# A change to a kernel

A Trainium2 kernel in raw Bass. Each change is traced through the code before it is run; then its result is given, and at the end why.

## The inputs

From the reference program:

~~~python
kernel_name = 'mk_macaron_d1_jaxref_r4_01ad4f'
~~~

The reference program's inputs, by name, type and shape:

~~~text
L0_attn_hidden_states: float32 [2, 2048, 256]
L0_attn_Wq: float32 [512, 256]
L0_attn_bq: float32 [512]
L0_attn_Wk: float32 [512, 256]
L0_attn_bk: float32 [512]
L0_attn_Wv: float32 [512, 256]
L0_attn_bv: float32 [512]
L0_attn_Wo: float32 [256, 512]
L0_attn_bo: float32 [256]
L0_ffn_w_gate: float32 [704, 256]
L0_ffn_w_up: float32 [704, 256]
L0_ffn_w_down: float32 [256, 704]
~~~

## The kernel

This version passes the check below. Parts that the changes do not touch are left out, as marked.

~~~python
from contextlib import ExitStack
import numpy as np
import concourse.bass as bass
from concourse import mybir
F32 = mybir.dt.float32
F32R = mybir.dt.float32r
ALU = mybir.AluOpType
ACT = mybir.ActivationFunctionType
AX_X = mybir.AxisListType.X
P = 128
BLOCK = 16
SIX = 6.0
# ... lines 13 to 18 left out
def macaron_kernel(nc, x_in, wq, bq, wk, bk, wv, bv, wo, bo, w_gate, w_up, w_down, out):
    T, D = x_in.shape
    I = w_gate.shape[0]
    E = wq.shape[0]
    B = 2
    S = T // B
    NT = T // P
    NS = S // P
    KD = D // P
    KE = E // P
    G = 2 * I
# ... lines 30 to 33 left out
    HK = I // P
    HR = I - HK * P
    NG = S // 512
    QT = 4
    NQ = NT // QT
    HQ = NQ // B
    CH = NS
# ... lines 41 to 43 left out
    NL = D + 2
    ROOT = float(np.sqrt(D))
    SCALE = 1.0 / float(np.sqrt(D))
    LEAD = 4
# ... lines 48 to 51 left out
    with ctx:
        def sb(name, shape, dt=F32, at=ctx):
            return at.enter_context(nc.sbuf_tensor(name, shape, dt))
# ... lines 55 to 66 left out
        nv = sb("nv", [P, KD, NL + D], F32R)
# ... lines 68 to 72 left out
        nmean = sb("nmean", [P, NT])
# ... lines 74 to 120 left out
        k_hi = sb("k_hi", [P, KD, S], F32R, at=att)
        k_lo = sb("k_lo", [P, KD, S], F32R, at=att)
        q_hi = sb("q_hi", [P, KD, QT * P], F32R, at=att)
        q_lo = sb("q_lo", [P, KD, QT * P], F32R, at=att)
        top = sb("top", [P, QT * P], at=att)
        plain = ExitStack()
        s_ring = sb("s_ring", [P, RING, QT * P], at=plain)
        plain.close()
        sb("slots_ahead_of_xk", [P, RING - 4, QT * P], at=plain)
        xk = sb("xk", [P, NS, D], at=plain)
        plain.close()
        sb("slots_ahead_of_xn", [P, RING - 2, QT * P], at=plain)
# ... lines 133 to 139 stand in the diff
        xv = sb("xv", [P, NS, 2 * D], F32R, at=att)
        m2 = sb("m2", [P, QT], at=att)
        mr = sb("mr", [P, QT], at=att)
# ... lines 143 to 147 left out
        bank_b = ps("bank_b", [P, 512])
# ... lines 149 to 154 left out
        dn = bank_b[:, 0:D]
# ... lines 156 to 158 left out
        woT_bank = (bank_b[:], bank2[:, 0, :])
        nv_bank = bank_b[:]
# ... lines 161 to 170 left out
        wc = {k: sem("w_" + k) for k in ("amax", "up", "neg", "inv", "y", "y_pool", "abs", "rnd", "grid", "q", "T", "hi",
                                         "sub", "lo")}
        aw = {k: sem("aw_" + k) for k in ("bcast", "bk", "row", "row_s", "woT", "woT_s", "m", "m_hi", "m_sub", "m_lo", "nv", "nv_hi",
# ... lines 174 to 185 left out
        T_done, hi_done, sub_done, lo_done = sem("T_done"), sem("hi_done"), sem("sub_done"), sem("lo_done")
        vector_lo, late_hi, late_lo = sem("vector_lo"), sem("late_hi"), sem("late_lo")
        dn_done, down_done, x_new, x_last = sem("dn_done"), sem("down_done"), sem("x_new"), sem("x_last")
# ... lines 189 to 192 left out
        xt_done, xvhi_done, xvlo_done, ones_set = sem("xt_done"), sem("xvhi_done"), sem("xvlo_done"), sem("ones_set")
        last_set, half_done, ahi_done, alo_done = sem("last_set"), sem("half_done"), sem("ahi_done"), sem("alo_done")
        asub_done, proj_done = sem("asub_done"), sem("proj_done")
        q_done, qhi_done, qlo_done, xb_done = sem("q_done"), sem("qhi_done"), sem("qlo_done"), sem("xb_done")
        s_done, evac_done, top_done, topT_done, m_done = (sem("s_done"), sem("evac_done"), sem("top_done"),
# ... lines 198 to 201 left out
        phi_done, plo_done, pv_done, ri_done, x_att = (sem("phi_done"), sem("plo_done"), sem("pv_done"),
                                                       sem("ri_done"), sem("x_att"))
# ... lines 204 to 223 left out
        def product_lowers(f, k):
            whole = sum(by_product(0, j) for j in range(-LEAD, NT)) if f else 0
            return whole + sum(by_product(f, j) for j in range(-LEAD, k + 1))
        def whole(f, k):
# ... lines 228 to 247 left out
        def vector_lowers(f, k):
            whole = sum(by_vector(0, j) for j in range(NT)) if f else 0
            return whole + sum(by_vector(f, j) for j in range(k + 1))
# ... lines 251 to 254 left out
        def yabs_of(f, k, lo, hi):
            return yabs_sb[:, lo:hi] if early(k) or f and (at(k, 0) or at(k, 1)) else yabs[:, lo:hi]
# ... lines 257 to 259 left out
            return (bank5[:, 3:5, :], bank2[:], bank5[:, 2:4, :], bank2[:])[g]
        def query_bank(n, e):
            if e == 0:
# ... lines 263 to 268 stand in the diff
        def sums_slot(m):
            if m == HQ - 1:
                return (CH * HQ + 12) % RING
            return (CH * NQ if m >= NQ - 2 else CH * (m + 2) + 2) % RING
        def sums_hi(m, kd):
            return p_lo[:, sums_slot(m) + kd, :]
        def sums_lo(m, kd):
            return p_lo[:, sums_slot(m) + KD + kd, :]
        def out_bank(m, a):
            if m == NQ - 1:
                return (bank_b[:], bank5[:, 3, :], bank5[:, 4, :], bank5[:, 3, :])[a]
            return (bank2[:, 0, :], bank_b[:])[a % 2]
        def score_buf(n, c):
            return s_ring[:, (CH * n + c) % RING, :]
        def lower_buf(n, c):
            return p_lo[:, (CH * n + c) % RING, :]
        def upper_buf(n, c):
# ... lines 286 to 291 stand in the diff
            return isinstance(c, int) and c == value
        def part(c):
            return 0 if hidden(c) else I, Z if ahead(c) else I
        def weight_groups():
            for j in range(0, GT, 4):
                tiles = range(j, min(j + 4, GT))
                cols = slice(j * P, (tiles[-1] + 1) * P)
# ... lines 299 to 309 left out
        def group_bank(n, hi_dst):
            if n < G1:
                return (bank4[:, 0, :], bank4[:, 1, :], bank_b[:])[n % 3][:, 0:hi_dst.shape[1]]
# ... lines 313 to 353 left out
        def _(pool):
# ... lines 355 to 426 left out
            def value_weights_less_last():
                pool.wait_ge(wv_in, 16)
                nc.gpsimd.tensor_tensor(out=wv_d[:], in0=wv_s[:], in1=wv_s[:, :, D - 1:D].to_broadcast([P, KE, D]),
                                        op=ALU.subtract).then_inc(aw["wv_d"], 1)
# ... lines 431 to 434 left out
            def ffn_step(f):
                def residual(t, par):
                    pool.wait_ge(down_done, (NT - 1) * f + t + 1)
# ... lines 438 to 444 left out
                def scaled_by_pool(k):
                    lo = 0 if whole(f, k) else I
# ... lines 447 to 509 left out
            def p_lower(n, c):
                pool.wait_ge(phi_done, CH * n + c + 1)
                nc.gpsimd.tensor_tensor(out=lower_buf(n, c), in0=score_buf(n, c), in1=upper_buf(n, c).bitcast(F32),
                                        op=ALU.subtract).then_inc(plo_done, 1)
            def add_bias(t):
# ... lines 515 to 520 left out
                nc.gpsimd.tensor_tensor(out=x[:, t, :], in0=x[:, t, :], in1=bias_row[:],
                                        op=ALU.add).then_inc(xb_done, 1)
            def keys_normalised(g):
                pool.wait_ge(o_nmr, NG + g + 1)
                if g:
                    pool.wait_ge(kT_done, NG + g)
                else:
                    pool.wait_ge(pv_done, CH * (HQ - 2) + 12)
                for a in range(4):
                    t = NS + 4 * g + a
# ... lines 531 to 553 stand in the diff
                    if n != HQ and c in (5, 7, 9, 11):
                        add_bias(QT * (n - 1) + (c - 5) // 2)
                    if n == HQ - 1 and c == 14:
                        keys_normalised(0)
                    if n == NQ - 1 and c == 3:
                        inverse_std(n - 3)
                if n == HQ:
                    for a in range(QT):
                        add_bias(QT * (n - 1) + a)
                    for g in range(NG):
                        sum_inputs_normalised(g)
                if n == 1:
                    output_std(NG * B - 1)
                if n == HQ - 1:
                    keys_normalised(1)
                if 3 <= n < NQ - 1:
                    inverse_std(n - 3)
            p_lower(NQ - 1, 0)
            second_ffn(-5, 1)
            for c in range(1, 4):
                p_lower(NQ - 1, c)
# ... lines 575 to 600 left out
        def _(dve):
# ... lines 602 to 638 left out
            def weight_grid(i):
# ... lines 640 to 650 left out
                nc.vector.scalar_tensor_tensor(out=wgrid[:, i % 2, :], in0=wabs_i, scalar=ROUND, in1=wrnd[:],
                                               op0=ALU.max, op1=ALU.subtract).then_inc(wc["grid"], 1)
# ... lines 653 to 666 left out
            def ffn_step(f):
# ... lines 668 to 674 left out
                def scales(k, par):
                    lo, hi = part(k)
# ... lines 677 to 697 left out
                def to_grid(k):
                    lo, hi = part(k)
# ... lines 700 to 709 left out
                    nc.vector.scalar_tensor_tensor(out=grid[:, lo:hi], in0=abs_k, scalar=ROUND,
                                                   in1=rounded[:, lo:hi], op0=ALU.max,
                                                   op1=ALU.subtract).then_inc(grid_done, 1)
                def scaled(k):
                    lo, hi = part(k)
# ... lines 715 to 753 left out
                def lower(k, par):
# ... lines 755 to 759 left out
                    nc.vector.tensor_tensor(out=T_hi[HR:P, par, HK + KD, :], in0=bank[HR:P, HK + KD, :],
                                            in1=T_hi[HR:P, par, HK + KD, :].bitcast(F32),
                                            op=ALU.subtract).then_inc(vector_lo, 1)
                def lower_late(k, par):
                    bank = T_bank(k).rearrange("p a (n t) -> p (a n) t", t=P)
                    dve.wait_ge(late_hi, 2 * f + k - NT + 3)
                    nc.vector.tensor_tensor(out=T_lo[:, par, 0:4, :], in0=bank[:, 0:4, :],
                                            in1=T_hi[:, par, 0:4, :].bitcast(F32),
                                            op=ALU.subtract).then_inc(late_lo, 1)
# ... lines 769 to 771 left out
                    nc.vector.tensor_tensor(out=T_hi[HR:P, par, HK + KD, :], in0=bank[HR:P, HK + KD, :],
                                            in1=T_hi[HR:P, par, HK + KD, :].bitcast(F32),
                                            op=ALU.subtract).then_inc(late_lo, 1)
# ... lines 775 to 824 left out
            def keys_lower(b, g):
                dve.wait_ge(khi_done, b * NG + (g + 1))
                cols = slice(g * 512, (g + 1) * 512)
                nc.vector.tensor_tensor(out=k_lo[:, :, cols], in0=keys_bank(b, g), in1=k_hi[:, :, cols].bitcast(F32),
                                        op=ALU.subtract).then_inc(klo_done, 1)
            def queries_lower(n, e):
                dve.wait_ge(qhi_done, KD * n + e + 1)
# ... lines 832 to 842 stand in the diff
                if kd == 0:
                    dve.wait_ge(pv_done, CH * m + 15)
                nc.vector.tensor_tensor(out=sums_lo(m, kd), in0=sum_bank[:, kd, :],
                                        in1=sums_hi(m, kd).bitcast(F32), op=ALU.subtract).then_inc(alo_done, 1)
# ... lines 847 to 853 stand in the diff
                    other = score_buf(n, 0)
# ... lines 855 to 862 stand in the diff
            def shift_of(n):
                r = r_all[:, QT * n:QT * (n + 1)]
                dve.wait_ge(m_done, n + 1)
# ... lines 866 to 870 left out
                nc.vector.tensor_tensor(out=shift[:], in0=mr[:], in1=r, op=ALU.subtract).then_inc(sh_done, 1)
            def shifted(n, c):
                dve.wait_ge(spread_done, n + 1)
                dve.wait_ge(evac_done, CH * n + c + 1)
                p = score_buf(n, c)
                nc.vector.tensor_tensor(out=p, in0=p, in1=shift_bank, op=ALU.subtract).then_inc(diff_done, 1)
            def inverse_sum(n, a):
                dve.wait_ge(proj_done, QT * n + a + 1)
                nc.vector.reciprocal(rinv[:, a:a + 1], out_bank(n, a)[:, D + 1:D + 2]).then_inc(ri_done, 1)
            def new_x(n, a):
                t = QT * n + a
                dve.wait_ge(ri_done, t + 1)
                nc.vector.scalar_tensor_tensor(out=x[:, t, :], in0=out_bank(n, a)[:, 0:D], scalar=rinv[:, a:a + 1],
                                               in1=x[:, t, :], op0=ALU.mult, op1=ALU.add).then_inc(x_att, 1)
            def finish(n, *which):
                if which[0] == 0:
                    if n:
                        dve.wait_ge(x_att, QT * n)
                    dve.wait_ge(xb_done, QT * (n + 1))
                inverse_sum(n, which[0])
                for a in which[1:]:
# ... lines 892 to 897 stand in the diff
                for a in range(2 if g == NG - 1 else 4):
                    t = NS + 4 * g + a
                    nc.vector.tensor_scalar(out=xn[:, a, :], in0=x[:, t, :], scalar1=nmean[:, t:t + 1],
# ... lines 901 to 908 left out
            keys_lower(0, 1)
            dve.wait_ge(x_new, NT - 1)
            dve.wait_ge(aw["rows_s"], 2)
# ... lines 912 to 920 stand in the diff
                    maximum(n - 1)
                    shift_of(n - 1)
# ... lines 923 to 931 left out
                    finish(n - 2, 0, 1)
# ... lines 933 to 936 left out
                    finish(n - 2, 2, 3)
# ... lines 938 to 946 left out
                    for c in range(8):
                        running_top(n, c)
                        if c + 12 < CH:
                            shifted(n - 1, c + 12)
                    sums_lower(n - 1, 0)
# ... lines 952 to 965 stand in the diff
                queries_lower(n, 0)
                maximum(n - 1)
                shift_of(n - 1)
# ... lines 969 to 976 stand in the diff
                    sums_lower(n - 2, 0)
                    sums_lower(n - 2, 1)
                    running_top(n, 0)
                    running_top(n, 1)
                    shifted(n - 1, 3)
                    finish(n - 2, 0, 1)
                    shifted(n - 1, 4)
                    finish(n - 2, 2, 3)
                    ahead_by, done = 3, 2
                for c in range(done, CH):
                    running_top(n, c)
# ... lines 988 to 994 left out
            n = NQ - 1
# ... lines 996 to 1011 left out
            finish(n - 1, 2, 3)
# ... lines 1013 to 1029 left out
            to_grid(0)
            scaled(1)
            second_product(2)
# ... lines 1033 to 1040 stand in the diff
        def _(act):
            act.wait_ge(half_set, 1)
            nc.scalar.activation(warm[:], mhalf[:, 0:1], ACT.Silu)
            act.wait_ge(ident_done, 1)
            nc.scalar.activation(neg_ident[:], ident[:], ACT.Copy, scale=-1.0).then_inc(neg_set, 1)
            nc.scalar.activation(nv[:, KD - 1, D:NL], ident[:, P - 2:P], ACT.Copy).then_inc(last_set, 1)
            def upper_group(n):
                _, hi_dst, lo_dst, _ = groups[n]
                act.wait_ge(wc["T"], n + 1)
                nc.scalar.activation(hi_dst, group_bank(n, hi_dst), ACT.Copy).then_inc(wc["hi"], 1)
            def lower_group(n):
                _, hi_dst, lo_dst, _ = groups[n]
                act.wait_ge(wc["sub"], n + 1)
                nc.scalar.activation(lo_dst, group_bank(n, hi_dst), ACT.Copy).then_inc(wc["lo"], 1)
# ... lines 1055 to 1097 left out
            def nv_upper():
                act.wait_ge(aw["nv"], KD)
# ... lines 1100 to 1143 left out
            def keys_upper(b, g):
                act.wait_ge(kT_done, b * NG + (g + 1))
                if b:
                    act.wait_ge(s_done, CH * HQ)
# ... lines 1148 to 1153 left out
            def keys_normalised_rest():
                act.wait_ge(o_nmr, 2 * NG)
                act.wait_ge(kT_done, 2 * NG - 1)
# ... lines 1157 to 1160 left out
            def sums_upper(m, kd):
                if kd == 0:
                    act.wait_ge(half_done, m + 1)
                    act.wait_ge(pv_done, CH * m + 14)
                else:
                    act.wait_ge(pv_done, CH * (m + 1))
                if m == NQ - 1:
                    act.wait_ge(proj_done, QT * m)
                nc.scalar.activation(sums_hi(m, kd), sum_bank[:, kd, :], ACT.Copy).then_inc(ahi_done, 1)
            def sums_rest(m, kd):
                act.wait_ge(asub_done, kd + 1)
                nc.scalar.activation(sums_lo(m, kd), sum_bank[:, kd, :], ACT.Copy).then_inc(alo_done, 1)
            def new_statistics(t):
                act.wait_ge(x_att, t + 1 if t < NT - QT else NT)
                statistics(t, NT + t)
            def ffn_step(f):
                def absolute(k):
                    lo, hi = part(k)
                    if last(k):
                        act.wait_ge(y_done, scaled_apart(f, k))
                        nc.scalar.activation(silu[:], z[:, lo:hi], ACT.Abs, scale=ROUND).then_inc(abs_done, 1)
# ... lines 1182 to 1185 left out
                    if f and at(k, 2):
                        act.wait_ge(x_att, NT)
                    if f == 0 and at(k, 0):
                        act.wait_ge(aw["row_s"], 1)
                    nc.scalar.activation(yabs_of(f, k, lo, hi), y[:, lo:hi], ACT.Abs, scale=ROUND).then_inc(abs_done, 1)
                def down_out(t, par):
# ... lines 1192 to 1194 left out
                    nc.scalar.activation(down[:, par, :], dn, ACT.Copy, scale=0.5).then_inc(down_done, 1)
# ... lines 1196 to 1347 left out
            def queries_upper(n):
                if n:
                    act.wait_ge(s_done, CH * n)
                for e in range(KD):
                    act.wait_ge(q_done, KD * n + e + 1)
                    nc.scalar.activation(q_hi[:, e, :], query_bank(n, e), ACT.Identity, bias=bqk[:, e:e + 1],
                                         scale=1.0).then_inc(qhi_done, 1)
            def sum_inputs_upper(b, g):
# ... lines 1356 to 1362 stand in the diff
                nc.scalar.activation(xv[:, 4 * g:4 * g + 4, 0:D - 1], of[:, :, 0:D - 1], ACT.Copy).then_inc(xvhi_done, 1)
            def evacuate(n, c):
                g = CH * n + c
                act.wait_ge(s_done, g + 1)
                if g >= RING:
                    act.wait_ge(pv_done, g - RING + 1)
                if n == HQ and c < 2:
                    act.wait_ge(kT_done, B * NG)
                if n % HQ != 1 and n >= 2 and c == 2:
                    act.wait_ge(proj_done, QT * (n - 1))
                if n == HQ and c == 12:
# ... lines 1374 to 1379 stand in the diff
                p = score_buf(n, c)
                nc.scalar.activation(p, p, ACT.Exp, scale=SCALE).then_inc(exp_done, 1)
            def p_upper(n, c):
                g = CH * n + c
                act.wait_ge(exp_done, g + 1)
                if g >= PR:
                    act.wait_ge(pv_done, g - PR + 1)
                else:
                    act.wait_ge(kT_done, NG)
                    act.wait_ge(xvlo_done, NG)
                nc.scalar.activation(upper_buf(n, c), score_buf(n, c), ACT.Copy).then_inc(phi_done, 1)
# ... lines 1391 to 1393 left out
            for edge, value in ((D, 1.0), (2 * D, 0.0)):
                nc.scalar.activation(xv[:, :, edge - 1:edge], mhalf[:, 0:NS].unsqueeze(2), ACT.Copy,
                                     scale=-2.0 * value).then_inc(ones_set, 1)
            bias_rows()
            sum_inputs_upper(0, 0)
# ... lines 1399 to 1411 left out
            for n in range(1, NQ):
                if n == HQ:
# ... lines 1414 to 1429 left out
                    p_upper(n - 1, 6)
                    keys_normalised_rest()
                    exponential(n - 1, 7)
                    p_upper(n - 1, 7)
                    keys_upper(1, 3)
                    for c in range(8, 10):
                        exponential(n - 1, c)
                        p_upper(n - 1, c)
                    for c in range(8):
                        if c + 10 < CH:
                            exponential(n - 1, c + 10)
                            p_upper(n - 1, c + 10)
                        evacuate(n, c)
                        if c in (3, 6):
                            new_statistics(QT * (n - 2) + c // 3 - 1)
                    sums_upper(n - 1, 0)
                    sums_upper(n - 1, 1)
                    evacuate(n, 8)
                    sum_inputs_upper(1, 0)
# ... lines 1449 to 1466 stand in the diff
                    exponential(n - 1, 1)
                    evacuate(n, 0)
                    sums_upper(n - 2, 0)
                    sums_upper(n - 2, 1)
                    p_upper(n - 1, 1)
                    evacuate(n, 1)
                for c in range(0 if n % HQ == 1 else 2, CH):
                    if n == NQ - 1 and c >= 9:
                        evacuate(n, c)
# ... lines 1476 to 1488 stand in the diff
            normalise(0)
            p_upper(n - 1, CH - 1)
            exponential(n, 0)
            absolute(-4)
            p_upper(n, 0)
            normalise(1)
            sums_upper(n - 1, 0)
            exponential(n, 1)
            sums_upper(n - 1, 1)
            p_upper(n, 1)
            for c in range(2, 4):
                exponential(n, c)
                p_upper(n, c)
# ... lines 1502 to 1505 left out
            for c in range(4, 9):
                exponential(n, c)
                p_upper(n, c)
# ... lines 1509 to 1538 left out
        def _(pe):
            def transpose(dst, src):
                return nc.tensor.transpose(dst, src, ident[:])
            def transpose_to(dst, src, first):
                return nc.tensor.matmul(dst, lhsT=src, rhs=ident[:], is_transpose=True, start=first, stop=True,
                                        skip_group_check=True)
# ... lines 1545 to 1558 left out
            def key_query_lower():
                pe.wait_ge(aw["m_hi"], 1)
                nc.tensor.matmul(m_bank, lhsT=neg_ident[:], rhs=m_hi[:].rearrange("p a d -> p (a d)"), start=False,
                                 stop=True, skip_group_check=True).then_inc(aw["m_sub"], 1)
# ... lines 1563 to 1569 left out
            def query_bias():
# ... lines 1571 to 1573 left out
                for n, col in enumerate(cols):
                    last = nc.tensor.matmul(bq_sum[:, n:n + 1], lhsT=col, rhs=one, start=n == 0, stop=True,
                                            skip_group_check=True)
# ... lines 1577 to 1584 left out
            def value_output_product(dt):
# ... lines 1586 to 1588 left out
                product(nv_bank[:, dt * D:(dt + 1) * D], wv_d[:, :, dt * P:(dt + 1) * P], woT,
                        dt == 0).then_inc(aw["nv"], 1)
            def value_output_lower():
                pe.wait_ge(aw["nv_hi"], 1)
                nc.tensor.matmul(nv_bank.rearrange("p (a d) -> p a d", d=D), lhsT=neg_ident[:], rhs=nv[:, :, 0:D],
                                 start=False, stop=True, skip_group_check=True).then_inc(aw["nv_sub"], 1)
# ... lines 1595 to 1599 left out
            def weight_lower(n):
                _, hi_dst, _, _ = groups[n]
                pe.wait_ge(wc["hi"], n + 1)
                nc.tensor.matmul(group_bank(n, hi_dst), lhsT=neg_ident[:], rhs=hi_dst, start=False, stop=True,
                                 skip_group_check=True).then_inc(wc["sub"], 1)
# ... lines 1605 to 1607 left out
            def transpose_group(n):
                srcs, hi_dst, _, pieces = groups[n]
                pe.wait_ge(wc["q"], pieces)
                if n < G1:
                    if n >= 3:
                        pe.wait_ge(wc["lo"], n - 2)
# ... lines 1614 to 1617 left out
                elif n == G1 + 2:
                    pe.wait_ge(wc["lo"], n - 1)
# ... lines 1620 to 1626 left out
            def gate_up(par, part):
                lo, hi = ((0, 512), (512, 1024), (1024, G))[part]
                terms = [(T, kd, w) for kd in range(KD)
# ... lines 1630 to 1637 left out
            def project_down_first(par, dn):
                terms = [(k, half) for k in range(HK) for half in (0, D)]
# ... lines 1640 to 1642 left out
            def project_down_rest(par, dn):
                terms = [(T_hi, HK + KD, HK, half) for half in (0, D)] + [(T_lo, k, k, 0) for k in range(HK)]
# ... lines 1645 to 1648 left out
            def transpose_chain(f, c):
# ... lines 1650 to 1654 left out
                for m, (n, col) in enumerate(cols):
# ... lines 1656 to 1658 left out
            def chain_lower(f, c, par):
                pe.wait_ge(hi_done, number(f, c))
                if hidden(c):
                    for bank in range(2):
                        last = nc.tensor.matmul(bank2[:, bank, :], lhsT=neg_ident[:],
                                                rhs=T_hi[:, par, 4 * bank:4 * bank + 4, :],
                                                start=False, stop=True, skip_group_check=True)
                else:
                    last = nc.tensor.matmul(bank2[:, 1, P:3 * P], lhsT=neg_ident[:],
                                            rhs=T_hi[:, par, HK:HK + KD, :],
                                            start=False, stop=True, skip_group_check=True)
                last.then_inc(sub_done, 1)
            def sums_subtracted(m, kd):
                pe.wait_ge(ahi_done, KD * m + kd + 1)
# ... lines 1673 to 1696 stand in the diff
                else:
                    pe.wait_ge(lo_done, product_lowers(f, k))
            def ffn_step(f):
                def step(c, par):
# ... lines 1701 to 1713 left out
                    if extra and c == 0:
                        transpose_group(G1 + 2)
                        pe.wait_ge(wc["lo"], G1 + 2)
                    if f and c == 0:
                        for kd in range(KD):
                            sums_subtracted(NQ - 1, kd)
                        pe.wait_ge(x_att, NT - QT)
# ... lines 1721 to 1732 left out
                    if f and c == 0:
                        project(NQ - 1, 0, 1, 2)
# ... lines 1735 to 1742 left out
                        weight_lower(G1 + 1)
                    if gated and c >= 0:
                        gate_up(1 - par, 2)
                    if hidden(c):
                        if f and c == 0:
                            project(NQ - 1, 3)
                        if f or c:
                            pe.wait_ge(down_done, (NT - 1) * f + c)
                        else:
                            pe.wait_ge(wc["lo"], len(groups))
                        pe.wait_ge(hi_done, number(f, c))
                        project_down_first(par, dn)
# ... lines 1755 to 1766 left out
                def down_late(par, dn):
                    pe.wait_ge(late_hi, 2 * f + par + 1)
                    if par == 0:
                        pe.wait_ge(down_done, (NT - 1) * f + NT - 2)
# ... lines 1771 to 1776 left out
                def down_late_rest(par, dn):
                    terms = [(T_lo, k, k, 0) for k in range(HK)] + [(T_hi, HK + KD, HK, half) for half in (0, D)]
# ... lines 1779 to 1824 left out
            pe.wait_ge(wc["lo"], G1)
# ... lines 1826 to 1835 left out
            rounds(0, -2)
            def queries(n, *halves):
                b, g = n // HQ, n % HQ
# ... lines 1839 to 1846 stand in the diff
                terms = [(m, kk, kd) for kd in range(KD)
                         for m, kk in ((m_hi, k_hi), (m_hi, k_lo), (m_lo, k_hi))]
                for e in halves or range(KD):
                    if n == 0 and e == 1:
                        pe.wait_ge(x_last, 1)
                    for i, (m, kk, kd) in enumerate(terms):
# ... lines 1853 to 1876 stand in the diff
                    last = transpose_to(top_bank(n)[:, a * P:(a + 1) * P], top[:, a * P:(a + 1) * P], a == 0)
                last.then_inc(topT_done, 1)
            def spread_shift(n):
                pe.wait_ge(sh_done, n + 1)
                if n:
                    pe.wait_ge(diff_done, CH * n)
                else:
                    pe.wait_ge(klo_done, NG)
                for a in range(QT):
                    last = transpose_to(shift_bank[:, a * P:(a + 1) * P],
                                        shift[:, a:a + 1].to_broadcast([P, P]), a == 0)
                last.then_inc(spread_done, 1)
            def weighted_half(n, c, kd, *parts):
                cols = slice(kd * P, (kd + 1) * P)
                for first in parts:
                    of, p = ((cols, upper_buf(n, c)), (slice(D + kd * P, D + (kd + 1) * P), upper_buf(n, c)),
                             (cols, lower_buf(n, c)))[first]
                    last = nc.tensor.matmul(sum_bank[:, kd, :], lhsT=xv[:, c, of], rhs=p,
                                            start=c == 0 and first == 0, stop=c == CH - 1 and first == 2,
                                            skip_group_check=True)
                if 2 in parts:
                    if kd:
                        last.then_inc(pv_done, 1)
                    elif c == CH - 1:
                        last.then_inc(half_done, 1)
            def wait_weighted(n, c):
                pe.wait_ge(phi_done, CH * n + c + 1)
                if n == 0 and c == 0:
                    pe.wait_ge(xvlo_done, NG)
                    pe.wait_ge(ones_set, 2)
                if n == HQ and c % 4 == 0:
                    pe.wait_ge(xvlo_done, NG + c // 4 + 1)
            def weighted_sum(n, c):
                wait_weighted(n, c)
                for kd in range(KD):
                    if c == 0 and n:
                        pe.wait_ge(alo_done, KD * (n - 1) + kd + 1)
# ... lines 1914 to 1932 left out
            scores(0, 0)
            pe.wait_ge(aw["rows_s"], 2)
            transpose_keys(0, 2)
            scores(0, 1)
            pe.wait_ge(klo_done, 2)
            transpose_keys(0, 3)
            for c in range(2, CH):
                scores(0, c)
# ... lines 1941 to 1953 stand in the diff
                            if c == 0:
                                project(n - 2, 2, 3)
                    for c in range(7):
                        scores(n, c)
                        weighted_sum(n - 1, c + 8)
                    scores(n, 7)
                    weighted_last(n - 1)
                    scores(n, 8)
                    project(n - 1, 0, 1)
                    scores(n, 9)
                    project(n - 1, 2, 3)
                    for c in range(10, CH):
                        scores(n, c)
# ... lines 1967 to 1978 stand in the diff
                            summed += 1
                    elif c == 0:
                        weighted_last(n - 2)
                    elif c == 1:
# ... lines 1983 to 1986 left out
                    elif 3 <= c < CH - 1 and c not in alone:
                        weighted_sum(n - 1, summed)
                        summed += 1
# ... lines 1990 to 1995 stand in the diff
                    weighted_pair(n - 1)
                    queries(n + 1)
                elif n + 1 < NQ:
# ... lines 1999 to 2001 left out
                    spread_shift(n)
                    weighted_sum(n - 1, CH - 2)
            n = NQ - 1
# ... lines 2005 to 2008 left out
            spread_shift(n)
# ... lines 2010 to 2015 left out
            chain_lower(1, -4, 0)
            weighted_sum(n, 2)
# ... lines 2018 to 2023 stand in the diff
            weighted_sum(n, 5)
            transpose_chain(1, -3)
# ... lines 2026 to 2028 left out
            pe.wait_ge(diff_done, CH * NQ)
# ... lines 2030 to 2067 left out
~~~

## The check

Each version is built for the chip and then run in the instruction-level simulator with its race detector on. The run must end, and the outputs must be finite and agree with the reference within bounds. A version can fail by a data race, a semaphore race, a deadlock, NaN or inf, wrong values, a read of memory that it has not written, or a refusal by the build. The simulator fills memory that was never written with NaN and refuses most reads of bytes that still belong to an earlier tile. The race detector takes semaphore waits and drains, with what follows from them, as order. Queue order serves between TensorE's matmuls and transposes, except in the row-tile case below; on another engine it does not order a compute instruction's write after an earlier compute instruction's read, whatever the distance. It also counts as data races, when nothing orders them, two engines on one PSUM bank and 32-partition quadrant, reads included; two matmuls from different row tiles of one tiling mode into one bank and quadrant; and two Pool instructions in which different Q7 cores both read or both write the same 16 partitions, the cores being counted from each operand's start partition. A wait on an engine's compute instruction covers its earlier compute instructions. Most reads of SBUF or PSUM bytes last written under another tensor's name are refused, padding included.

## Change 1, to the kernel above

~~~diff
--- before.py
+++ after.py
@@ -133,7 +133,7 @@
         xn = sb("xn", [P, 4, D], at=plain)
         plain.close()
         sb("slots_ahead_of_xt", [P, 14, QT * P], at=plain)
-        xt = sb("xt", [P, 8, D], at=plain)
+        xt = sb("xt", [P, 12, D], at=plain)
         plain.close()
         p_lo = sb("p_lo", [P, RING, QT * P], F32R, at=att)
         p_hi = sb("p_hi", [P, PR, QT * P], F32R, at=att)
@@ -263,6 +263,8 @@
                 return bank5[:, 0, :]
             return bank2[:, 1, :] if n else bank5[:, 1, :]
         def top_bank(n):
+            if n in (0, HQ, NQ - 1):
+                return bank_b[:]
             return bank2[:, 1, :] if n == HQ - 1 else bank5[:, 1, :]
         def keys_input(b, g, a):
             return xn[:, a, :] if b else xk[:, 4 * g + a, :]
@@ -286,6 +288,12 @@
             return p_hi[:, (CH * n + c) % PR, :]
         def score_bank(c):
             return bank5[:, c % 2, :]
+        def xt_group(g):
+            return xt[:, 4 * (g % 3):4 * (g % 3) + 4, :]
+        def from_ring(n, c):
+            return n == 0 and c < CH - 1 or n == HQ and 8 <= c < CH - 1
+        def from_bank_first(n, c):
+            return c == CH - 1 and n in (0, HQ - 1, HQ, NQ - 1)
         def tops(n, c):
             return (CH - 1) * n + c
         def at(c, value):
@@ -531,23 +539,18 @@
                     nc.gpsimd.tensor_scalar(out=xn[:, a, :], in0=x[:, t, :], scalar1=nmean[:, t:t + 1],
                                             scalar2=rstd[:, t:t + 1], op0=ALU.add,
                                             op1=ALU.mult).then_inc(xk2_done, 1)
-            def sum_inputs_lower(g):
-                pool.wait_ge(xvhi_done, g + 1)
-                t = slice(4 * g, 4 * g + 4)
-                nc.gpsimd.tensor_tensor(out=xv[:, t, D:2 * D - 1], in0=xk[:, t, 0:D - 1],
-                                        in1=xv[:, t, 0:D - 1].bitcast(F32), op=ALU.subtract).then_inc(xvlo_done, 1)
             def sum_inputs_normalised(g):
                 if g < 2:
                     pool.wait_ge(pv_done, CH * (HQ - 1) + 14)
+                elif g == 2:
+                    pool.wait_ge(pv_done, CH * HQ)
                 else:
-                    pool.wait_ge(xvlo_done, NG + g - 1)
+                    pool.wait_ge(xvlo_done, NG + 1)
                 for a in range(4):
                     t = NS + 4 * g + a
-                    nc.gpsimd.tensor_scalar(out=xt[:, 4 * (g % 2) + a, :], in0=x[:, t, :], scalar1=nmean[:, t:t + 1],
+                    nc.gpsimd.tensor_scalar(out=xt_group(g)[:, a, :], in0=x[:, t, :], scalar1=nmean[:, t:t + 1],
                                             scalar2=rstd[:, t:t + 1], op0=ALU.add,
                                             op1=ALU.mult).then_inc(xt_done, 1)
-            for g in range(NG):
-                sum_inputs_lower(g)
             for n in range(1, NQ):
                 for c in range(CH):
                     p_lower(n - 1, c)
@@ -832,11 +835,11 @@
                 nc.vector.scalar_tensor_tensor(out=q_lo[:, e, :], in0=query_bank(n, e), scalar=bqk[:, e:e + 1],
                                                in1=q_hi[:, e, :].bitcast(F32), op0=ALU.add,
                                                op1=ALU.subtract).then_inc(qlo_done, 1)
-            def sum_inputs_lower(g):
-                dve.wait_ge(xvhi_done, NG + g + 1)
+            def sum_inputs_lower(b, g):
+                dve.wait_ge(xvhi_done, NG * b + g + 1)
                 t = slice(4 * g, 4 * g + 4)
-                of = slice(4 * (g % 2), 4 * (g % 2) + 4)
-                nc.vector.tensor_tensor(out=xv[:, t, D:2 * D - 1], in0=xt[:, of, 0:D - 1],
+                of = xt_group(g) if b else xk[:, t, :]
+                nc.vector.tensor_tensor(out=xv[:, t, D:2 * D - 1], in0=of[:, :, 0:D - 1],
                                         in1=xv[:, t, 0:D - 1].bitcast(F32), op=ALU.subtract).then_inc(xvlo_done, 1)
             def sums_lower(m, kd):
                 dve.wait_ge(ahi_done, KD * m + kd + 1)
@@ -847,7 +850,10 @@
             def running_top(n, c):
                 if c == 0:
                     return
-                dve.wait_ge(evac_done, CH * n + c + 1)
+                if from_bank_first(n, c):
+                    dve.wait_ge(s_done, CH * n + c + 1)
+                else:
+                    dve.wait_ge(evac_done, CH * n + c + 1)
                 if c == 1:
                     if n:
                         dve.wait_ge(topT_done, n)
@@ -855,8 +861,8 @@
                 else:
                     dve.wait_ge(top_done, tops(n, c) - 1)
                     other = top[:]
-                nc.vector.tensor_tensor(out=top[:], in0=score_bank(c) if n else score_buf(n, c), in1=other,
-                                        op=ALU.max).then_inc(top_done, 1)
+                nc.vector.tensor_tensor(out=top[:], in0=score_buf(n, c) if from_ring(n, c) else score_bank(c),
+                                        in1=other, op=ALU.max).then_inc(top_done, 1)
             def maximum(n):
                 dve.wait_ge(topT_done, n + 1)
                 nc.vector.reduce_max(m2[:], top_bank(n).rearrange("p (a k) -> p a k", k=P), AX_X).then_inc(m_done, 1)
@@ -892,6 +898,17 @@
                     inverse_sum(n, a)
                     new_x(n, a - 1)
                 new_x(n, which[-1])
+            def finish_last(n):
+                dve.wait_ge(x_att, QT * n)
+                dve.wait_ge(xb_done, QT * (n + 1))
+                inverse_sum(n, 0)
+                inverse_sum(n, 1)
+                new_x(n, 1)
+                new_x(n, 0)
+                inverse_sum(n, 2)
+                new_x(n, 2)
+                inverse_sum(n, 3)
+                new_x(n, 3)
             def keys_normalised(g):
                 dve.wait_ge(o_nmr, NG + g + 1)
                 dve.wait_ge(kT_done, NG + g)
@@ -912,9 +929,15 @@
             for t in range(QT):
                 row_term(t)
             row_terms_whole(0)
+            sum_inputs_lower(0, 0)
             keys_lower(0, 2)
+            running_top(0, 1)
             keys_lower(0, 3)
-            for c in range(1, CH):
+            running_top(0, 2)
+            for g in range(1, NG):
+                sum_inputs_lower(0, g)
+                running_top(0, g + 2)
+            for c in range(NG + 2, CH):
                 running_top(0, c)
             for n in range(1, NQ):
                 if n == HQ:
@@ -952,14 +975,15 @@
                     sums_lower(n - 1, 1)
                     running_top(n, 8)
                     finish(n - 1, 0, 1)
+                    sum_inputs_lower(1, 0)
                     running_top(n, 9)
-                    sum_inputs_lower(0)
                     finish(n - 1, 2, 3)
+                    sum_inputs_lower(1, 1)
                     running_top(n, 10)
-                    sum_inputs_lower(1)
+                    sum_inputs_lower(1, 2)
                     running_top(n, 11)
                     running_top(n, 12)
-                    sum_inputs_lower(2)
+                    sum_inputs_lower(1, 3)
                     for c in range(13, CH):
                         running_top(n, c)
                     continue
@@ -969,8 +993,6 @@
                 queries_lower(n, 1)
                 shifted(n - 1, 0)
                 shifted(n - 1, 1)
-                if n == HQ + 1:
-                    sum_inputs_lower(3)
                 ahead_by, done = 2, 0
                 if n % HQ != 1:
                     shifted(n - 1, 2)
@@ -1033,8 +1055,7 @@
             to_grid(1)
             scales(2, 0)
             second_lower(0, 0)
-            finish(n, 0, 1, 2)
-            finish(n, 3)
+            finish_last(n)
             second_product(3)
             ffn_rounds(second_ffn, 1)
         @block.scalar
@@ -1356,7 +1377,7 @@
                 if b:
                     act.wait_ge(xt_done, 4 * (g + 1))
                     act.wait_ge(pv_done, CH * HQ)
-                    of = xt[:, 4 * (g % 2):4 * (g % 2) + 4, :]
+                    of = xt_group(g)
                 else:
                     act.wait_ge(xk_done, 4 * (g + 1))
                     of = xk[:, 4 * g:4 * g + 4, :]
@@ -1374,6 +1395,8 @@
                     act.wait_ge(proj_done, QT * n)
                 if n == HQ + 1 and c == 0:
                     act.wait_ge(xvlo_done, 2 * NG)
+                if from_bank_first(n, c):
+                    act.wait_ge(top_done, tops(n, c))
                 nc.scalar.activation(score_buf(n, c), score_bank(c), ACT.Copy).then_inc(evac_done, 1)
             def exponential(n, c):
                 act.wait_ge(diff_done, CH * n + c + 1)
@@ -1449,18 +1472,15 @@
                     evacuate(n, 9)
                     sum_inputs_upper(1, 1)
                     evacuate(n, 10)
-                    new_statistics(QT * (n - 2) + 2)
+                    sum_inputs_upper(1, 2)
                     evacuate(n, 11)
                     evacuate(n, 12)
-                    sum_inputs_upper(1, 2)
+                    sum_inputs_upper(1, 3)
                     evacuate(n, 13)
                     evacuate(n, 14)
                     evacuate(n, 15)
-                    new_statistics(QT * (n - 2) + 3)
                     continue
                 queries_upper(n)
-                if n == HQ + 1:
-                    sum_inputs_upper(1, 3)
                 if n % HQ != 1:
                     exponential(n - 1, 0)
                     p_upper(n - 1, 0)
@@ -1476,13 +1496,19 @@
                         exponential(n - 1, c)
                         if c != 13 and c < CH - 1:
                             p_upper(n - 1, c if c < 13 else c - 1)
+                    elif c < 2:
+                        exponential(n - 1, c)
+                        evacuate(n, c)
+                        p_upper(n - 1, c)
                     else:
                         exponential(n - 1, c)
                         p_upper(n - 1, c)
                         evacuate(n, c)
                     if n == 1 and c in (4, 7):
                         statistics(NT - 2 + (c - 4) // 3, NT - 2 + (c - 4) // 3)
-                    if n >= 2 and c in (4, 7, 10, 13):
+                    if n == HQ + 1 and c >= 4 and c % 2 == 0:
+                        new_statistics(QT * (n - 2) - 2 + (c - 4) // 2)
+                    elif n >= 2 and n != HQ + 1 and c in (4, 7, 10, 13):
                         new_statistics(QT * (n - 2) + (c - 4) // 3)
             n = NQ - 1
             p_upper(n - 1, CH - 2)
@@ -1673,24 +1699,27 @@
                 nc.tensor.matmul(sum_bank[:, kd, :], lhsT=neg_ident[:], rhs=sums_hi(m, kd), start=False, stop=True,
                                  skip_group_check=True).then_inc(asub_done, 1)
             def project(m, *which):
-                pe.wait_ge(ahi_done, KD * (m + 1))
-                pe.wait_ge(alo_done, KD * (m + 1))
                 if m == 0:
                     pe.wait_ge(last_set, 1)
                     pe.wait_ge(down_done, NT - 1)
-                for a in which:
-                    if m == NQ - 1:
-                        pe.wait_ge(x_att, QT * m + (a if a == 3 else 0))
-                    elif m or a >= 2:
-                        pe.wait_ge(x_att, QT * m + a - 1)
-                    q = slice(a * P, (a + 1) * P)
-                    terms = [(sums_hi, 1, 0, NL), (sums_lo, 1, 0, NL), (sums_hi, 1, NL, NL + D),
-                             (sums_hi, 0, 0, D), (sums_lo, 0, 0, D), (sums_hi, 0, NL, NL + D)]
-                    for i, (part, kd, lo, hi) in enumerate(terms):
-                        last = nc.tensor.matmul(out_bank(m, a)[:, 0:hi - lo], lhsT=part(m, kd)[:, q],
-                                                rhs=nv[:, kd, lo:hi], start=i == 0, stop=i == len(terms) - 1,
-                                                skip_group_check=True)
-                    last.then_inc(proj_done, 1)
+                for kd in range(KD):
+                    whole = m == NQ - 1 or kd == KD - 1
+                    pe.wait_ge(ahi_done, KD * (m + 1) if whole else KD * m + kd + 1)
+                    pe.wait_ge(alo_done, KD * (m + 1) if whole else KD * m + kd + 1)
+                    for a in which:
+                        if kd == 0 and m == NQ - 1:
+                            pe.wait_ge(x_att, QT * m + (1 if a == 3 else 0))
+                        elif kd == 0 and (m or a >= 2):
+                            pe.wait_ge(x_att, QT * m + a - 1)
+                        q = slice(a * P, (a + 1) * P)
+                        width = NL if kd == KD - 1 else D
+                        terms = [(sums_hi, 0, width), (sums_hi, NL, NL + D), (sums_lo, 0, width)]
+                        for i, (part, lo, hi) in enumerate(terms):
+                            last = nc.tensor.matmul(out_bank(m, a)[:, 0:hi - lo], lhsT=part(m, kd)[:, q],
+                                                    rhs=nv[:, kd, lo:hi], start=kd == 0 and i == 0,
+                                                    stop=kd == KD - 1 and i == 2, skip_group_check=True)
+                        if kd == KD - 1:
+                            last.then_inc(proj_done, 1)
             def wait_lowered(f, k):
                 if by_vector(f, k):
                     pe.wait_ge(vector_lo, vector_lowers(f, k))
@@ -1839,8 +1868,8 @@
                 pe.wait_ge(klo_done, b * NG + g + 1)
                 if n == HQ:
                     pe.wait_ge(m_done, HQ)
-                elif n == 1:
-                    pe.wait_ge(evac_done, CH - 1)
+                elif n and n % HQ == 1:
+                    pe.wait_ge(evac_done, CH * n - 1)
                 elif n:
                     pe.wait_ge(top_done, tops(n - 1, CH - 2))
                 cols = slice(g * QT * P, (g + 1) * QT * P)
@@ -1853,24 +1882,38 @@
                         last = nc.tensor.matmul(query_bank(n, e), lhsT=m[:, kd, e * P:(e + 1) * P],
                                                 rhs=kk[:, kd, cols], start=i == 0, stop=i == len(terms) - 1)
                     last.then_inc(q_done, 1)
-            def scores(n, c):
-                pe.wait_ge(qlo_done, KD * n + 1 if c == 0 else KD * (n + 1))
+            def scores_half(n, c, kd):
+                if c < 2:
+                    pe.wait_ge(qlo_done, KD * n + kd + 1)
+                t = slice(c * P, (c + 1) * P)
+                for i, (kk, q) in enumerate(((k_hi, q_hi), (k_hi, q_lo), (k_lo, q_hi))):
+                    last = nc.tensor.matmul(score_bank(c), lhsT=kk[:, kd, t], rhs=q[:, kd, :],
+                                            start=kd == 0 and i == 0, stop=kd == KD - 1 and i == 2,
+                                            skip_group_check=True)
+                if kd == KD - 1:
+                    last.then_inc(s_done, 1)
+            def wait_scores(n, c):
                 pe.wait_ge(klo_done, NG + NG if n >= HQ else c // 4 + 1)
-                if c == 1 and n and n != HQ:
+                if c == 1 and n % HQ == 1:
+                    pe.wait_ge(evac_done, CH * n)
+                elif c == 1 and n and n != HQ:
                     pe.wait_ge(m_done, n)
                 if c >= 2:
                     pe.wait_ge(evac_done, CH * n + c - 1)
-                if c >= 3 and n:
+                if c >= 3 and not from_ring(n, c - 2):
                     pe.wait_ge(top_done, tops(n, c - 2))
-                t = slice(c * P, (c + 1) * P)
-                terms = [(kk, q, kd) for kd in range(KD)
-                         for kk, q in ((k_hi, q_hi), (k_hi, q_lo), (k_lo, q_hi))]
-                for i, (kk, q, kd) in enumerate(terms):
-                    if c == 0 and i == 3:
-                        pe.wait_ge(qlo_done, KD * (n + 1))
-                    last = nc.tensor.matmul(score_bank(c), lhsT=kk[:, kd, t], rhs=q[:, kd, :],
-                                            start=i == 0, stop=i == len(terms) - 1)
-                last.then_inc(s_done, 1)
+            def scores(n, c):
+                wait_scores(n, c)
+                for kd in range(KD):
+                    scores_half(n, c, kd)
+            def scores_pair(n):
+                wait_scores(n, 0)
+                scores_half(n, 0, 0)
+                spread_shift(n - 1)
+                wait_scores(n, 1)
+                scores_half(n, 1, 0)
+                scores_half(n, 0, 1)
+                scores_half(n, 1, 1)
             def transpose_top(n):
                 pe.wait_ge(top_done, tops(n, CH - 1))
                 for a in range(QT):
@@ -1941,13 +1984,13 @@
             queries(1, 0)
             transpose_top(0)
             queries(1, 1)
-            spread_shift(0)
             for n in range(1, NQ):
                 if n == HQ:
                     project(n - 2, 0, 1)
                     for g, last_c in ((1, 3), (2, 6), (3, 8)):
                         pe.wait_ge(klo_done, NG + g)
-                        pe.wait_ge(qlo_done, KD * (n + 1))
+                        if g == 1:
+                            pe.wait_ge(qlo_done, KD * n + 1)
                         transpose_keys(1, g)
                         for c in range({1: 0, 2: 3, 3: 6}[g], last_c):
                             weighted_sum(n - 1, c)
@@ -1967,12 +2010,14 @@
                     queries(n + 1, 0)
                     transpose_top(n)
                     queries(n + 1, 1)
-                    spread_shift(n)
                     continue
                 alone = SCORES_ALONE.get(n, ())
                 summed = 0
+                if n % HQ == 1:
+                    scores_pair(n)
                 for c in range(CH):
-                    scores(n, c)
+                    if n % HQ != 1 or c >= 2:
+                        scores(n, c)
                     if n % HQ == 1:
                         if 2 <= c < CH - 1:
                             weighted_sum(n - 1, summed)
@@ -1990,6 +2035,7 @@
                 if n == HQ - 1:
                     weighted_sum(n - 1, CH - 4)
                     transpose_top(n)
+                    pe.wait_ge(evac_done, CH * HQ)
                     transpose_keys(1, 0)
                     weighted_sum(n - 1, CH - 3)
                     spread_shift(n)
@@ -2018,6 +2064,7 @@
             project(n - 1, 2, 3)
             weighted_sum(n, 3)
             wait_lowered(1, -4)
+            pe.wait_ge(evac_done, CH * NQ)
             gate_up(0, 0)
             gate_up(0, 1)
             weighted_sum(n, 4)
~~~

### Trace

1. Hunks in order.
 - `xt` grows from 8 to 12 rows.
 - `top_bank` is `bank_b` for n = 0, HQ, NQ-1.
 - `xt_group`, `from_ring` and `from_bank_first` are new.
 - The Pool `sum_inputs_lower` is removed. `sum_inputs_normalised` gets new waits for g = 2 and 3.
 - DVE `sum_inputs_lower(b, g)` covers both batches.
 - `running_top` picks bank or ring; for some c = 15 it runs before the evacuation.
 - `finish_last` replaces `finish(n, 0, 1, 2)` and `finish(n, 3)`.
 - ACT: `evacuate` gains a `top_done` wait; upper groups, evacuations and statistics are reordered.
 - PE: `project` becomes kd-outer, and its last x_att wait drops from `a` to 1 for a = 3. `queries` waits change, scores are halved and paired, and the key-transposition waits change. `evac_done` waits are added, among them those before `transpose_keys(1, 0)` and `gate_up(0, 0)`.

2. Sizes. `for g, last_c in ((1, 3), (2, 6), (3, 8))` and the `c + 12 < CH` loops fit NG = 4, CH = 16, NQ = 8, HQ = 4, KD = 2, D = 256, QT = 4, NT = 32. RING is unseen. `evacuate` guards chunks 64 and 65 with kT_done (xn at RING-2), chunk 80 with xvlo_done (xt at slot 14) and chunk 76 specially (sums); all three fit RING = 22. A slot is 2 KiB, so xt now holds slots 14-19, xn 20-21, and sums(3) 10-13.

3. Does the larger `xt` overwrite live slots? Chunks 58-63 last used slots 14-19. Groups 0 and 1 (slots 14-17, chunks 58-61) wait pv_done 62. Group 2 (18-19, chunks 62-63) waits pv_done 64. Group 3 reuses group 0 and waits xvlo_done 5, the first DVE lower of batch 1, which itself followed xvhi_done 5. The next overwrite is evacuate(5, 0), under `act.wait_ge(xvlo_done, 2 * NG)`. Order holds.

4. With the Pool lower gone, does anything overwrite `xk` early? It spans slots 18-25, that is ring 18-21 and p_hi 0-3. Chunk 18 is evacuate(1, 2). The ACT queue runs p_upper(0, 0) first, and that waits xvlo_done NG and kT_done NG. The new order moves evacuations 16 and 17 ahead of `p_upper`, and those slots lie below 18. ACT's copies for batch 0 sit partly in unprinted lines, so their position is not judged.

5. Top from the ring: running_top(0, c) reads `score_buf`, and `shifted(0, c)` later writes it on the same engine, where queue order does not order a write after a read. `shifted` waits spread_done, which follows sh_done, m_done, topT_done and top_done 15, so the read is covered. For c = 15 at n = 0, 3, 4, 7, DVE reads the bank after s_done and ACT waits `top_done, tops(n, c)`, so the two never share the bank.

6. Bank 1 reuse after a late evacuation of chunk 15: scores_pair waits evac_done CH*n for n = 1 and 5, the transposition of keys (1, 0) waits 64, and `gate_up(0, 0)` waits 128. Query half 0 in `bank5[:, 0, :]` for n = 5 waits evac_done 79, which is chunk 14, read by the running top only from the ring.

7. `bank_b` as top bank. At n = 0, transpose_top waits top_done 15. DVE had waited x_new NT-1 earlier, which follows the Pool residuals and ACT's down copies. At n = 4, finish(3, 2, 3) precedes running_top(4, 15) on DVE, so that wait covers its reads. At n = 7, ACT reaches sums_upper(6) only after exponential(7, 0), hence after spread_shift(7), so project(6) follows maximum(7).

8. kd-outer `project`: (0, 1) holds open groups in `bank2[:, 0, :]` and `bank_b`, which differ. For m = 7, a = 0, 1, 2 use `bank_b`, `bank5[:, 3, :]` and `bank5[:, 4, :]`. One start occurs per bank, so no first matmul clears another group. a = 3 reuses `bank5[:, 3, :]`.

9. a = 3 at m = 7 waits x_att 28 + 1 = 29. `finish_last` issues `new_x(n, 1)` first, so 29 means tile 1 was read out of `bank5[:, 3, :]`. For that bank the count is exact. new_x(7, 0), reading `bank_b[:, 0:D]`, now brings x_att to 30. Formerly a = 3 waited 31, which covered tiles 0, 1 and 2.

10. What does PE write next in `bank_b`? In step c = 0 of the second FFN the printed run is `project(NQ - 1, 3)`, then `pe.wait_ge(down_done, (NT - 1) * f + c)`, `pe.wait_ge(hi_done, number(f, c))` and `project_down_first(par, dn)`, with `dn = bank_b[:, 0:D]`. Does a wait there cover new_x(7, 0)? down_done is asked for 31 + 0, already met by the first FFN.

11. hi_done for c = 0: DVE runs `second_lower(0, 0)` ahead of `finish_last(n)`, and that lower takes T_hi of c = 0 as `in1`. That upper therefore exists before `finish_last` begins and cannot depend on new_x(7, 0). ACT's printed wait on x_att NT sits at `at(k, 2)`, later. The earlier `x_att, NT - QT` gives only 28. The three unprinted lines of `project_down_first` follow its term list, and its arguments carry no f or c.

12. So PE may start overwriting `bank_b[:, 0:256]` with only x_att 29 known, while new_x(7, 0) reads those bytes. The Trainium skill's PSUM page says TensorE writing a bank and quadrant while VectorE reads it is a collision that nothing arbitrates. The six matmuls of `project(NQ - 1, 3)` give time but no order. If the write lands early, tile 28's attention output is also wrong.

13. Remaining places. DVE waits in `finish_last` do not cycle: project(7, 3) needs only tile 1, and inverse_sum(3) comes last. ri_done 30 for tile 1 is met by the second reciprocal. The weaker qlo_done 9 before transpose_keys(1, 1) frees `bank5[:, 0, :]`; query half 1 is in `bank2[:, 1, :]`, and the batch 1 key bank lies in unprinted lines, so no finding rests there.

14. Ranking: the one fault found is the unordered pair of new_x(7, 0)'s read and project_down_first's write in `bank_b`. The lowered x_att wait together with the swapped order removed its only cover. No earlier failure appears in the printed lines, so a data race is the forecast.

Verdict before the run: it fails with a data race (chance of passing: 7 in 100).

### Result

The version failed with a data race.

~~~text
PsumBankConflict: PSUM bank conflict (core 0): PE WRITE(bank_b) and the earlier DVE READ(bank_b) both use PSUM bank 7, partitions 0-31, and nothing orders them: the earlier instruction is DVE instruction #817 and engine PE is only synchronized with DVE instructions through #816.
Prior Instruction I-3706 : DVE TensorScalarPtr wait:S[ri_done]>=29 out=[dt.float32@x_set+7168:[[8192, 128], [1, 256]]] in=[dt.float32@bank_b_set:[[512, 128], [1, 256]], dt.float32@rinv_set:[[4, 128], [1, 1]], dt.float32@x_set+7168:[[8192, 128], [1, 256]]] op0=AluOpType.mult reverse0=False op1=AluOpType.add reverse1=False apply_transpose=False is_tensor_scalar_addr=False is_scalar_tensor_tensor=True is_tensor_tensor_scan=False negate_second_output=False  update:S[x_att]++1
Current Instruction I-11894 :  PE Matmult wait:S[hi_done]>=41 out=[dt.float32@bank_b_set:[[512, 128], [1, 256]]] in=[dt.float32r@wd_hl_set:[[3072, 128], [1, 256]], dt.float32r@T_hi_set:[[2048, 128], [1, 128]]] start_tensor_calc=True stop_tensor_calc=False tile_size=(128, 128) tile_position=(0, 0) 
~~~

## Trying a fix

Steps 9 to 12 found this: DVE #816 is new_x(7, 1), #817 new_x(7, 0), whose wait is ri_done 29; the PE write carries hi_done 41. PE needs x_att 30 before bank_b; 31, after project(NQ - 1, 3), also restores tile 2's former cover.

~~~diff
--- before.py
+++ after.py
@@ -1776,4 +1776,5 @@
                         if f and c == 0:
                             project(NQ - 1, 3)
+                            pe.wait_ge(x_att, QT * (NQ - 1) + 3)
                         if f or c:
                             pe.wait_ge(down_done, (NT - 1) * f + c)
~~~

The wait for x_att 31 stands before project_down_first, so the reads of bank_b and of bank5[:, 4, :] end first, while project(NQ - 1, 3) still starts at 29. It cannot deadlock: new_x(7, 2) needs proj_done 31, and tiles 0 to 2 are projected earlier in PE order. The remaining risk is a second fault in left-out lines, such as bank reuse around the reordered statistics or sums, that this report hid. Chance of passing: 85 in 100.

The patched version passed the check.

The pass confirms that x_att 31, placed after `project(NQ - 1, 3)`, holds PE back until `new_x(7, 0)` has read `bank_b`; the patched version was not run on a chip. It cures the fault but adds more order than that pair needs, since 30 would cover it. Whether the read of `bank5[:, 4, :]` by `new_x(7, 2)` needs the 31 is not decided: that bank's next writer is not identified in the printed lines. Given up is the overlap of `project_down_first` with tile 2's reciprocal and `new_x`. The early start of the last projection stays. No other place to mend shows.

## Why change 1 failed

The rule is the check's own: one PSUM bank and quadrant serves one engine at a time. The Trainium skill's PSUM page makes it a chip hazard too: an overlapping TensorE write and VectorE read raise `PSUM_COLLISION` and can return wrong data. Whether the two accesses overlap in time on a chip was not tested. Before the change the projection of a = 3 itself waited for tiles 0, 1 and 2, and PE's queue carried that order to its later writes.

The trace in hindsight. Steps 9 to 12 decided it, and they hold. Step 11 rested partly on left-out lines, the body of `project_down_first` and of `second_lower`; the message bears it out by showing `hi_done` as the matmul's wait and no synchronization with the read. Step 4 left ACT's batch 0 copies open and step 13 the batch 1 key bank; the patched version leaves those lines as they are and passes the check.

To carry over. When a wait on a shared counter is lowered and the increments behind it are reordered, list every read the old count covered and find, for each bank those reads use, what still holds back its next writer.
